# A change to a kernel

A Trainium2 kernel in Tile. Each change is traced through the code before it is run; then its result is given, and at the end why.

## The reference

~~~python
import numpy as np
import jax
import jax.numpy as jnp
def _softmax(x, axis=-1):
    return jax.nn.softmax(x, axis=axis)
def _gelu(x):
    return jax.nn.gelu(x, approximate=True)
def _silu(x):
    return jax.nn.silu(x)
def _sigmoid(x):
    return jax.nn.sigmoid(x)
def _layernorm(x, axis=-1, eps=1e-5):
    m = jnp.mean(x, axis=axis, keepdims=True)
    v = jnp.var(x, axis=axis, keepdims=True)
    return (x - m) / jnp.sqrt(v + eps)
def _scatter_add(tgt, idx, src, axis=0):
    return tgt.at[idx].add(src)
def _segment_sum(src, seg, n):
    return jax.ops.segment_sum(src, seg, n)
kernel_name = 'mk_adj_preln_d2_adj_512_c6f238'
def setup_inputs(seed: int = 0):
    np.random.seed(seed)
    _w = jnp.asarray
    def _rec_inputs():
        import jax
        import jax.numpy as jnp
        _gk = jax.random.key(seed)
        x = -0.0002928 + 1 * jax.random.normal(jax.random.fold_in(_gk, 1), (64, 256, 512), jnp.float32)
        _a = jax.random.bernoulli(jax.random.fold_in(_gk, 2), 0.015625, (64, 256, 256))
        _a = jnp.logical_or(_a, jnp.swapaxes(_a, -1, -2))
        _a = jnp.logical_or(_a, jnp.eye(256, dtype=bool))
        adj = _a
        return x, adj
    x, adj = _rec_inputs()
    def _L0_gnn_setup():
        import jax, jax.numpy as jnp
        import numpy as np
        HEAD_NUM = 8
        THRESHOLD = 0.1
        NEG = -10000000000.0
        COS_EPS = 1e-08
        B, S, D = (8, 1024, 512)
        D_OUT = 512
        key = jax.random.key(seed)
        ks = jax.random.split(key, 12)
        embs = jax.random.normal(ks[0], (B, S, D), dtype=jnp.float32)
        lengths = jax.random.randint(ks[1], (B,), S // 2, S + 1)
        pad = jnp.arange(S)[None, :] >= lengths[:, None]
        score_mask = pad[:, :, None] | pad[:, None, :]
        sc = 1.0 / np.sqrt(D)
        mk = lambda k, shp: jax.random.normal(k, shp, dtype=jnp.float32) * sc
        return {'embs': embs, 'score_mask': score_mask, 'map_w': mk(ks[2], (D, D)), 'map_b': jnp.zeros((D,), jnp.float32), 'q_w': mk(ks[3], (D, D)), 'q_b': jnp.zeros((D,), jnp.float32), 'k_w': mk(ks[4], (D, D)), 'k_b': jnp.zeros((D,), jnp.float32), 'gcn_map_w': mk(ks[5], (D_OUT, D)), 'gcn_map_b': jnp.zeros((D_OUT,), jnp.float32), 'gcn_W': jax.random.normal(ks[6], (D_OUT // HEAD_NUM, D_OUT // HEAD_NUM), dtype=jnp.float32) * (1.0 / np.sqrt(D_OUT // HEAD_NUM))}
    _L0_gnn_all = _L0_gnn_setup()
    _L0_gnn_in = {k: v for k, v in _L0_gnn_all.items() if k in ('map_w', 'map_b', 'q_w', 'q_b', 'k_w', 'k_b', 'gcn_map_w', 'gcn_map_b', 'gcn_W', )}
    del _L0_gnn_all
    def _L1_gnn_setup():
        import jax, jax.numpy as jnp
        import numpy as np
        QUERY_DIM = 512
        HEADS = 4
        DIM_HEAD = 64
        INNER = HEADS * DIM_HEAD
        B, N = (4, 2048)
        key = jax.random.key(seed)
        ks = jax.random.split(key, 6)
        s = 1.0 / np.sqrt(QUERY_DIM)
        x = jax.random.normal(ks[0], (B, N, QUERY_DIM), dtype=jnp.float32)
        adjacency_mask = jax.random.randint(ks[1], (B, N, N), 0, 2) > 0
        Wq = jax.random.normal(ks[2], (QUERY_DIM, INNER), dtype=jnp.float32) * s
        Wk = jax.random.normal(ks[3], (QUERY_DIM, INNER), dtype=jnp.float32) * s
        Wv = jax.random.normal(ks[4], (QUERY_DIM, INNER), dtype=jnp.float32) * s
        Wo = jax.random.normal(ks[5], (INNER, QUERY_DIM), dtype=jnp.float32) * (1.0 / np.sqrt(INNER))
        bo = jnp.zeros((QUERY_DIM,), dtype=jnp.float32)
        return {'x': x, 'adjacency_mask': adjacency_mask, 'Wq': Wq, 'Wk': Wk, 'Wv': Wv, 'Wo': Wo, 'bo': bo}
    _L1_gnn_all = _L1_gnn_setup()
    _L1_gnn_in = {k: v for k, v in _L1_gnn_all.items() if k in ('Wq', 'Wk', 'Wv', 'Wo', 'bo', )}
    del _L1_gnn_all
    return {
        "x": x,
        "adj": adj,
        "L0_gnn_map_w": _L0_gnn_in["map_w"],
        "L0_gnn_map_b": _L0_gnn_in["map_b"],
        "L0_gnn_q_w": _L0_gnn_in["q_w"],
        "L0_gnn_q_b": _L0_gnn_in["q_b"],
        "L0_gnn_k_w": _L0_gnn_in["k_w"],
        "L0_gnn_k_b": _L0_gnn_in["k_b"],
        "L0_gnn_gcn_map_w": _L0_gnn_in["gcn_map_w"],
        "L0_gnn_gcn_map_b": _L0_gnn_in["gcn_map_b"],
        "L0_gnn_gcn_W": _L0_gnn_in["gcn_W"],
        "L1_gnn_Wq": _L1_gnn_in["Wq"],
        "L1_gnn_Wk": _L1_gnn_in["Wk"],
        "L1_gnn_Wv": _L1_gnn_in["Wv"],
        "L1_gnn_Wo": _L1_gnn_in["Wo"],
        "L1_gnn_bo": _L1_gnn_in["bo"],
    }
def reference(x, adj, L0_gnn_map_w, L0_gnn_map_b, L0_gnn_q_w, L0_gnn_q_b, L0_gnn_k_w, L0_gnn_k_b, L0_gnn_gcn_map_w, L0_gnn_gcn_map_b, L0_gnn_gcn_W, L1_gnn_Wq, L1_gnn_Wk, L1_gnn_Wv, L1_gnn_Wo, L1_gnn_bo):
    import jax
    import jax.numpy as jnp
    def _L0_gnn_ref(embs, score_mask, map_w, map_b, q_w, q_b, k_w, k_b, gcn_map_w, gcn_map_b, gcn_W):
        import jax, jax.numpy as jnp
        import numpy as np
        HEAD_NUM = 8
        THRESHOLD = 0.1
        NEG = -10000000000.0
        COS_EPS = 1e-08
        B, S, D = (8, 1024, 512)
        D_OUT = 512
        b, s, d = embs.shape
        h, dk = (HEAD_NUM, d // HEAD_NUM)
        sm = score_mask[:, None, :, :]
        keep = (~sm[..., 0:1]).astype(embs.dtype)
        m = embs @ map_w.T + map_b
        sem = m.reshape(b, s, h, dk).transpose(0, 2, 1, 3)
        norm = jnp.maximum(jnp.linalg.norm(sem, axis=-1, keepdims=True), COS_EPS)
        n = sem / norm
        cos = jnp.einsum('bhsd,bhtd->bhst', n, n)
        cos = cos * (~sm).astype(cos.dtype)
        cos_adj = (cos > THRESHOLD).astype(embs.dtype)
        q = (m @ q_w.T + q_b).reshape(b, s, h, dk).transpose(0, 2, 1, 3)
        k = (m @ k_w.T + k_b).reshape(b, s, h, dk).transpose(0, 2, 1, 3)
        scores = jnp.einsum('bhsd,bhtd->bhst', q, k) / jnp.sqrt(jnp.asarray(dk, embs.dtype))
        scores = jnp.where(sm, NEG, scores)
        p_attn = jax.nn.softmax(scores, axis=-1) * keep
        adj = cos_adj * p_attn
        hk = gcn_map_w.shape[0] // h
        sem_h = (embs @ gcn_map_w.T + gcn_map_b).reshape(b, s, h, hk).transpose(2, 0, 1, 3)
        adj_h = adj.transpose(1, 0, 2, 3)
        Ax = jnp.einsum('hbst,hbtd->hbsd', adj_h, sem_h)
        AxW = Ax @ gcn_W.T
        denom = adj_h.sum(-1, keepdims=True) + 1.0
        out = jax.nn.relu(AxW / denom)
        out = out.transpose(1, 2, 0, 3).reshape(b, s, h * hk)
        return out
    def _L1_gnn_ref(x, adjacency_mask, Wq, Wk, Wv, Wo, bo):
        import jax, jax.numpy as jnp
        import numpy as np
        QUERY_DIM = 512
        HEADS = 4
        DIM_HEAD = 64
        INNER = HEADS * DIM_HEAD
        B, N = (4, 2048)
        scale = DIM_HEAD ** (-0.5)
        def split_heads(t):
            b, n, _ = t.shape
            return t.reshape(b, n, HEADS, DIM_HEAD).transpose(0, 2, 1, 3)
        q = split_heads(x @ Wq)
        k = split_heads(x @ Wk)
        v = split_heads(x @ Wv)
        sim = jnp.einsum('bhid,bhjd->bhij', q, k) * scale
        neg = -jnp.finfo(sim.dtype).max
        sim = jnp.where(adjacency_mask[:, None, :, :], sim, neg)
        attn = jax.nn.softmax(sim, axis=-1)
        out = jnp.einsum('bhij,bhjd->bhid', attn, v)
        out = out.transpose(0, 2, 1, 3).reshape(x.shape[0], x.shape[1], INNER)
        return out @ Wo + bo
    h = jnp.maximum(_layernorm(x, axis=-1), 0.0)
    x = x + _L0_gnn_ref(h, adj, L0_gnn_map_w, L0_gnn_map_b, L0_gnn_q_w, L0_gnn_q_b, L0_gnn_k_w, L0_gnn_k_b, L0_gnn_gcn_map_w, L0_gnn_gcn_map_b, L0_gnn_gcn_W)
    h = jnp.maximum(_layernorm(x, axis=-1), 0.0)
    x = x + _L1_gnn_ref(h, adj, L1_gnn_Wq, L1_gnn_Wk, L1_gnn_Wv, L1_gnn_Wo, L1_gnn_bo)
    return x
~~~

## The kernel

This version passes the check below. Parts that the changes do not touch are left out, as marked.

~~~python
from contextlib import ExitStack
import concourse.bass as bass
import concourse.tile as tile
from concourse import mybir
from concourse.masks import make_identity
from concourse._compat import with_exitstack
F32 = mybir.dt.float32
BF16 = mybir.dt.bfloat16
I32 = mybir.dt.int32
U8 = mybir.dt.uint8
AF = mybir.ActivationFunctionType
ALU = mybir.AluOpType
AX = mybir.AxisListType
BIG = 2.0 ** 100
LN_EPS = 1e-5
COS_EPS = 1e-8
# ... lines 17 to 28 stand in the diff
            nc.scalar.dma_start(out=self.gt[j * DH:(j + 1) * DH, j * DH:(j + 1) * DH], in_=a["gcn_WT"])
        self.gb = const.tile([P, D // P], F32, name="gb")
        nc.scalar.dma_start(out=self.gb, in_=a["gcn_map_b"].rearrange("(c p) -> p c", p=P))
        self.ident_b = const.tile([P, P], BF16, name="ident_b")
        nc.vector.tensor_copy(self.ident_b, self.ident)
        self.ones = const.tile([P, DH], F32, name="ones")
        nc.vector.memset(self.ones, 1.0)
        self.blk32 = const.tile([P, 32], F32, name="blk32")
        nc.vector.memset(self.blk32, 0.0)
        self.sel = const.tile([P, 2, P], F32, name="sel")
        for j in range(2):
            nc.vector.memset(self.blk32[j * DH:(j + 1) * DH, j * 16:(j + 1) * 16], 1.0)
            for k in range(2):
# ... lines 42 to 48 stand in the diff
        t = self.const.tile([128, ap.shape[0] // 128, ap.shape[1]], F32, name=name)
        self.nc.gpsimd.dma_start(out=t, in_=ap.rearrange("(c p) f -> p c f", p=128))
        return t
    def load_seven(self, key, name):
# ... lines 53 to 59 stand in the diff
    def finish_seven(self, t):
        sub = self.nc.vector.tensor_sub
        sub(t[:, 5], t[:, 2], t[:, 3])
        sub(t[:, 3], t[:, 3], t[:, 0])
        sub(t[:, 4], t[:, 2], t[:, 3])
        sub(t[:, 6], t[:, 1], t[:, 4])
    def load_b(self, key, name):
        ap = self.a[key]
        t = self.const.tile([128, ap.shape[0] // 128], F32, name=name)
        self.nc.scalar.dma_start(out=t, in_=ap.rearrange("(c p) -> p c", p=128))
        return t
    def load_rest(self):
        self.wq, self.bq = self.load_seven("q_wT", "wq"), self.load_b("q_b", "bq")
        self.wk, self.bk = self.load_seven("k_wT", "wk"), self.load_b("k_b", "bk")
        self.wv1 = self.load_w("Wv", "wv1")
        self.wq1, self.wk1 = self.load_w("Wq", "wq1"), self.load_w("Wk", "wk1")
        self.wo1 = self.load_w("Wo", "wo1")
        bo = self.a["bo"]
        self.bo_b = self.const.tile([128, bo.shape[0]], F32, name="bo_b")
        self.nc.gpsimd.dma_start(out=self.bo_b, in_=bass.AP(tensor=bo.tensor, offset=bo.offset,
                                                            ap=[[0, 128], [1, bo.shape[0]]]))
    def load_folded(self, gws):
# ... lines 82 to 101 stand in the diff
    x, adj = a["x"], a["adj"]
    B, S, D = x.shape
    P, DH = 128, 64
    H0, NKC = D // DH, D // P
    INNER = a["Wq"].shape[1]
    NIC = INNER // P
    NT = S // P
    SCALE = DH ** -0.5
    io = ctx.enter_context(tc.tile_pool(name="io", bufs=4))
    sb2 = ctx.enter_context(tc.tile_pool(name="sb2", bufs=2))
    sb1 = ctx.enter_context(tc.tile_pool(name="sb1", bufs=1))
    small = ctx.enter_context(tc.tile_pool(name="small", bufs=4))
    ring = ctx.enter_context(tc.tile_pool(name="ring", bufs=8, space=bass.MemoryType.PSUM))
# ... lines 115 to 117 left out
    def bank(name, shape=(P, 2, S), dtype=F32):
        return ring.tile(list(shape), dtype, tag="bank", name=name)
    class Graph:
        pass
    def load(i):
        g = Graph()
        g.i, g.last, g.e, g.d = i, i == B - 1, {}, {}
        g.xs = io.tile([P, NT, D], F32, tag="xs", name=f"xs{i}")
        nc.sync.dma_start(out=g.xs, in_=x_t[i])
        g.ad = io.tile([P, NT, S], U8, tag="ad", name=f"ad{i}", bufs=3)
        nc.sync.dma_start(out=g.ad, in_=adj_t[i])
        return g
    def moments(g, tag):
        st = small.tile([P, NT, 6], F32, tag="st", name=f"st{tag}")
        g.mv = small.tile([P, NT, 2], F32, tag="mv", name=f"mv{tag}")
# ... lines 133 to 135 left out
        g.rs = small.tile([P, NT], F32, tag="rs", name=f"rs{tag}")
        nc.vector.tensor_scalar_add(g.rs, g.mv[:, :, 1], LN_EPS)
    def deviations(g):
        nc.scalar.activation(g.rs, g.rs, AF.Sqrt)
        nc.vector.reciprocal(g.rs, g.rs)
    def normalized(g, tag):
        g.xn = []
        for t in range(NT):
            xn = sb2.tile([P, D], F32, tag="xn", name=f"xn{tag}_{t}")
            nc.vector.tensor_scalar(xn, g.xs[:, t, :], g.mv[:, t, 0:1], g.rs[:, t:t + 1],
# ... lines 146 to 152 stand in the diff
                nc.tensor.transpose(p[:, c, :], xn[:, c * P:(c + 1) * P], w.ident)
            nc.scalar.activation(hT[:, :, t * P:(t + 1) * P], p, AF.Relu)
        return hT
    def features_first(wt, src, ms, name):
        p = bank(name)
        nk = wt.shape[1]
        for n, m in enumerate(ms):
            for c in range(nk):
                nc.tensor.matmul(p[:, n, :], wt[:, c, m * P:(m + 1) * P], src[:, c, :],
# ... lines 162 to 251 stand in the diff
        nc.vector.tensor_scalar_max(g.rn, p, COS_EPS * COS_EPS)
    def spread(g):
        ps = [bank(f"p_b{g.i}_{h}") for h in range(2)]
        for k in range(2):
            for h in range(2):
                r = slice(h * DH, (h + 1) * DH)
                nc.tensor.matmul(ps[h][:, k, :], w.sel[r, k, :], g.rn[r, :], start=True, stop=True)
        g.nT = sb1.tile([P, NKC, S], F32, tag="nT", name=f"nT{g.i}")
        for h in range(2):
            c = slice(2 * h, 2 * h + 2)
# ... lines 262 to 271 stand in the diff
            for s in range(2):
# ... lines 273 to 284 stand in the diff
                                           op0=ALU.is_gt, op1=ALU.mult)
    def halves(e, name):
        d = sb2.tile([P, 2, S], F32, tag="d", name=f"d{name}", bufs=6)
        nc.gpsimd.tensor_add(d, e[:, :, :S], e[:, :, S:])
        return d
    def weighed(av, n, vs, q, h0):
        for j in range(NT):
# ... lines 292 to 295 left out
        far(co, g.e[c])
        if not g.last:
            for j in range(NT):
                nc.gpsimd.tensor_add(g.d[c], g.d[c], g.e[c][:, :, j * S:(j + 1) * S])
    def values(g, n):
        av = bank(f"av{g.i}_{n}")
        for c in (2 * n, 2 * n + 1):
# ... lines 303 to 309 stand in the diff
                parts = [g.d[c][:, s, :]]
# ... lines 311 to 337 stand in the diff
    def values1(b):
        av = bank(f"av1_{b.i}")
        for c in range(NIC):
            weighed(av, c, b.v, b.e1[c], 2 * c)
        b.avs1 = sb1.tile([P, NIC, S], F32, tag="avs1", name=f"avs1_{b.i}")
        nc.scalar.copy(b.avs1, av)
    def sums1(b):
        zb = bank(f"zb{b.i}")
        for c in range(NIC):
            for s in range(2):
                parts = [b.e1[c][:, s, j * S:(j + 1) * S] for j in range(NT)] if b.last else [b.d1[c][:, s, :]]
                for m, part in enumerate(parts):
                    nc.tensor.matmul(zb[s * DH:(s + 1) * DH, c, :], w.ones, part,
                                     start=(m == 0), stop=(m == len(parts) - 1))
# ... lines 352 to 376 stand in the diff
                co[c] = products(g.nT, g.nT, c, f"co{i}_{c}")
            if b and c == 1:
                sc = [products(b.k1T, b.q1T, k, f"sc1_{b.i}_{k}") for k in range(NIC)]
# ... lines 380 to 398 stand in the diff
        if b:
            values1(b)
            sums1(b)
# ... lines 402 to 408 stand in the diff
        if nx:
            p_n = norms(nx)
# ... lines 411 to 417 stand in the diff
        if nx:
            next(k)
            lengths(nx, p_n)
        if g:
            moments(g, f"1_{i}")
        if nx:
            next(k)
        if g:
            deviations(g)
        if n2:
            deviations(n2)
        if g:
# ... lines 430 to 435 stand in the diff
            nc.sync.dma_start(out=out_t[b.i], in_=b.xs)
        if i + 3 < B:
            graphs[i + 3] = load(i + 3)
        if g:
            hT = turned(g, f"1_{i}")
# ... lines 441 to 447 stand in the diff
        if g:
            g.v = sb1.tile([P, NT, INNER], F32, tag="v", name=f"v{i}")
            p = bank(f"p_v{i}", [P, NT, INNER])
            for t in range(NT):
                for c in range(NKC):
                    nc.tensor.matmul(p[:, t, :], hT[:, c, t * P:(t + 1) * P], w.wv1[:, c, :],
                                     start=(c == 0), stop=(c == NKC - 1))
            nc.scalar.copy(g.v, p)
            g.q1T = sb1.tile([P, NIC, S], F32, tag="q1T", name=f"q1T{i}")
            g.k1T = sb1.tile([P, NIC, S], F32, tag="k1T", name=f"k1T{i}")
# ... lines 458 to 466 stand in the diff
        graphs.update({n: load(n) for n in range(1, min(3, B))})
        w.load_rest()
        def first(n):
            edges(graphs[n])
# ... lines 471 to 493 stand in the diff
            period(i)
@with_exitstack
def general_path(ctx, tc, a, w, out):
    nc = tc.nc
    x, adj = a["x"], a["adj"]
    B, S, D = x.shape
    P, DH = 128, 64
    H0, NKC = D // DH, D // P
    INNER = a["Wq"].shape[1]
    H1, NIC = INNER // DH, INNER // P
    NT = S // P
    SCALE = DH ** -0.5
# ... lines 506 to 511 stand in the diff
    small = ctx.enter_context(tc.tile_pool(name="gsmall", bufs=4))
    ps2 = ctx.enter_context(tc.tile_pool(name="gps2", bufs=2, space=bass.MemoryType.PSUM))
    ps1 = ctx.enter_context(tc.tile_pool(name="gps1", bufs=4, space=bass.MemoryType.PSUM))
    blk = one.tile([P, P], F32, tag="gblk", name="gblk")
    nc.vector.memset(blk, 0.0)
    for j in range(P // DH):
        nc.vector.memset(blk[j * DH:(j + 1) * DH, j * DH:(j + 1) * DH], 1.0)
# ... lines 519 to 521 left out
    def bank(name, shape):
        return ps1.tile(shape, F32, tag="gbank", name=name)
    def norm_relu_T(xs, tag):
        hT = one.tile([P, NKC, S], F32, tag="ghT", name=f"ghT{tag}")
        for t in range(NT):
            st = small.tile([P, 6], F32, tag="gst", name=f"gst{tag}_{t}")
            mv = small.tile([P, 2], F32, tag="gmv", name=f"gmv{tag}_{t}")
            rs = small.tile([P, 1], F32, tag="grs", name=f"grs{tag}_{t}")
# ... lines 530 to 533 left out
            nc.vector.reciprocal(rs, rs)
            xn = two.tile([P, D], F32, tag="gxn", name=f"gxn{tag}_{t}")
            nc.vector.tensor_scalar(xn, xs[:, t, :], mv[:, 0:1], rs, op0=ALU.subtract, op1=ALU.mult)
            p = bank(f"gp_t{tag}_{t}", [P, NKC, P])
            for c in range(NKC):
                nc.tensor.transpose(p[:, c, :], xn[:, c * P:(c + 1) * P], w.ident)
            nc.scalar.activation(hT[:, :, t * P:(t + 1) * P], p, AF.Relu)
        return hT
    def features_first(wt, src, m, name):
        p = bank(name, [P, S])
        nk = wt.shape[1]
        for c in range(nk):
            nc.tensor.matmul(p, wt[:, c, m * P:(m + 1) * P], src[:, c, :], start=(c == 0), stop=(c == nk - 1))
        return p
    def tokens_first(wt, src, t, name):
        nk, width = wt.shape[1], wt.shape[2]
        p = bank(name, [P, width])
        for c in range(nk):
            nc.tensor.matmul(p, src[:, c, t * P:(t + 1) * P], wt[:, c, :], start=(c == 0), stop=(c == nk - 1))
        return p
    def exp_scores(neg, qT, kT, t, c0, name, sums=None):
        sc = ps2.tile([P, 2, 2, S], F32, tag="gsc", name=f"gsc{name}")
        for s in range(2):
            nc.tensor.matmul(sc[:, s], w.ident_b, neg[:, t:t + 1, :].to_broadcast([P, 2, S]),
                             start=True, stop=False)
        for i in range(2):
            for s in range(2):
                nc.tensor.matmul(sc[:, s, i, :], qT[s * DH:(s + 1) * DH, c0 + i, t * P:(t + 1) * P],
                                 kT[s * DH:(s + 1) * DH, c0 + i, :], start=False, stop=(i == 1))
        mx = small.tile([P, 2, 2], F32, tag="gmx", name=f"gmx{name}")
        nc.vector.tensor_reduce(mx, sc, AX.X, ALU.max)
        nc.vector.tensor_scalar_mul(mx, mx, -SCALE)
        e = two.tile([P, 2, 2, S], F32, tag="ge", name=f"ge{name}")
        for s in range(2):
            for i in range(2):
                j = 2 * i + s
                nc.scalar.activation(e[:, s, i, :], sc[:, s, i, :], AF.Exp, bias=mx[:, s, i:i + 1], scale=SCALE,
                                     accum_out=None if sums is None else sums[:, j:j + 1])
        return e
    def mix(e, v, h0, name):
        eT = two.tile([P, 2, 2, NT, P], F32, tag="geT", name=f"geT{name}")
        for s in range(2):
            p = bank(f"gp_eT{name}_{s}", [P, 2, NT, P])
            for i in range(2):
                for k in range(NT):
                    nc.tensor.transpose(p[:, i, k, :], e[:, s, i, k * P:(k + 1) * P], w.ident)
            nc.vector.tensor_copy(eT[:, s], p)
        av = bank(f"gp_av{name}", [P, 4, DH + 1])
        for i in range(2):
            for s in range(2):
                j = 2 * i + s
                for k in range(NT):
# ... lines 586 to 591 stand in the diff
        ad = one.tile([P, NT, S], U8, tag="gad", name="gad")
        nc.sync.dma_start(out=ad, in_=adj_t[:, bass.ds(b * NT, NT), :])
        neg0 = one.tile([P, NT, S], BF16, tag="gneg0", name="gneg0")
        nc.gpsimd.tensor_scalar(neg0, ad, -BIG, 0.0, op0=ALU.mult, op1=ALU.add)
        neg1 = one.tile([P, NT, S], BF16, tag="gneg1", name="gneg1")
        nc.gpsimd.tensor_scalar(neg1, ad, -1.0, BIG, op0=ALU.add, op1=ALU.mult)
        keep = one.tile([P, NT], F32, tag="gkeep", name="gkeep")
        nc.gpsimd.tensor_scalar(keep, ad[:, :, 0], -1.0, 1.0, op0=ALU.mult, op1=ALU.add)
        hT = norm_relu_T(xs, "0")
# ... lines 601 to 612 stand in the diff
            sq = two.tile([P, S], F32, tag="gsq", name=f"gsq{m}")
            nc.gpsimd.tensor_mul(sq, mT[:, m, :], mT[:, m, :])
            p = bank(f"gp_n{m}", [P, S])
            nc.tensor.matmul(p, blk, sq, start=True, stop=True)
            rn = two.tile([P, S], F32, tag="grn", name=f"grn{m}")
            nc.vector.tensor_scalar_max(rn, p, COS_EPS * COS_EPS)
            nc.scalar.activation(rn, rn, AF.Sqrt)
            nc.vector.reciprocal(rn, rn)
            nc.gpsimd.tensor_mul(nT[:, m, :], mT[:, m, :], rn)
        qT = one.tile([P, NKC, S], F32, tag="gqT", name="gqT")
        kT = one.tile([P, NKC, S], F32, tag="gkT", name="gkT")
        for m in range(NKC):
            p = features_first(wq, mT, m, f"gp_q{m}")
            nc.scalar.activation(qT[:, m, :], p, AF.Identity, bias=w.bq[:, m:m + 1])
            p = features_first(wk, mT, m, f"gp_k{m}")
            nc.vector.tensor_scalar_add(kT[:, m, :], p, w.bk[:, m:m + 1])
        for t in range(NT):
            for g in range(H0 // 4):
                name = f"0_{t}_{g}"
                zs = small.tile([P, 4], F32, tag="gzs", name=f"gzs{name}")
                e = exp_scores(neg0, qT, kT, t, 2 * g, name, sums=zs)
# ... lines 634 to 639 left out
                nc.vector.scalar_tensor_tensor(e, co, THRESHOLD, e, op0=ALU.is_gt, op1=ALU.mult)
                av = mix(e, sem, 4 * g, name)
                r = small.tile([P, 4], F32, tag="gr", name=f"gr{name}")
                nc.vector.scalar_tensor_tensor(r, av[:, :, DH], keep[:, t:t + 1], zs, op0=ALU.mult, op1=ALU.add)
                nc.vector.reciprocal(r, r)
                nc.vector.tensor_scalar_mul(r, r, keep[:, t:t + 1])
                o = two.tile([P, 4, DH], F32, tag="go", name=f"go{name}")
                nc.vector.scalar_tensor_tensor(o, av[:, :, :DH], 0.0, r[:, :, None].to_broadcast([P, 4, DH]),
                                               op0=ALU.max, op1=ALU.mult)
                xg = xs[:, t, g * 4 * DH:(g + 1) * 4 * DH]
                nc.gpsimd.tensor_add(xg, xg, o.rearrange("p h d -> p (h d)"))
        hT = norm_relu_T(xs, "1")
# ... lines 652 to 663 left out
        for t in range(NT):
# ... lines 665 to 675 left out
            oT = two.tile([P, NIC, P], F32, tag="goT", name=f"goT{name}")
# ... lines 677 to 704 left out
):
# ... lines 706 to 708 left out
    P = 128
    const = ctx.enter_context(tc.tile_pool(name="const", bufs=1))
    w = Weights(nc, const, a)
    B = x.shape[0]
    chk = const.tile([P, B, 4], F32, name="chk")
# ... lines 714 to 716 left out
    with tc.tile_pool(name="fps", bufs=1, space=bass.MemoryType.PSUM) as psum:
        nc.vector.tensor_single_scalar(chk, chk, SUM_MAX, op=ALU.is_le)
# ... lines 719 to 731 left out
def kernel(**inputs):
# ... lines 733 to 739 left out
    for name in _INS:
# ... lines 741 to 743 left out
        args.append(nc.dram_tensor(f"in_{name}_dram", a.shape, _mybir.dt.from_np(a.dtype), kind="ExternalInput").ap())
# ... lines 745 to 749 left out
~~~

## The check

Each version is built for the chip and then run in the instruction-level simulator with its race detector on. The run must end, and the outputs must be finite and agree with the reference within bounds. A version can fail by a data race, a semaphore race, a deadlock, NaN or inf, wrong values, a read of memory that it has not written, or a refusal by the build. The simulator fills memory that was never written with NaN and refuses most reads of bytes that still belong to an earlier tile. Tile gives a tile its slot at its first write; tiles of one tag take their slots in the order in which the code first writes them, while other ready work may be reordered; a deadlock over slots is found when the kernel is built.

## Change 1, to the kernel above

~~~diff
--- before.py
+++ after.py
@@ -17,12 +17,13 @@
 THRESHOLD = 0.1
 SUM_MAX = 2.0 ** 60
 class Weights:
+    BLOCKS = ((0, 0), (1, 0), (1, 1), (0, 1))
     def __init__(self, nc, const, a):
         P, D, DH = 128, a["x"].shape[2], 64
         self.nc, self.const, self.a = nc, const, a
         self.ident = const.tile([P, P], F32, name="ident")
         make_identity(nc, self.ident)
-        self.wm, self.bm = self.load_w("map_wT", "wm"), self.load_b("map_b", "bm")
+        self.wm, self.bm = self.load_seven("map_wT", "wm"), self.load_b("map_b", "bm")
         self.gt = const.tile([P, P], F32, name="gt")
         nc.vector.memset(self.gt, 0.0)
         for j in range(2):
@@ -42,7 +43,11 @@
                 r = 32 * k + 16 * j
                 nc.vector.tensor_add(self.sel[:, k, j * DH:(j + 1) * DH], self.ident[:, r:r + 1].to_broadcast([P, DH]),
                                      self.ident[:, r + DH:r + DH + 1].to_broadcast([P, DH]))
-        self.wc = const.tile([P, D // P, D], F32, name="wc")
+        self.two = const.tile([P, 2, 32], F32, name="two")
+        nc.vector.memset(self.two, 0.0)
+        for n in range(2):
+            nc.vector.memset(self.two[:, n, n:n + 1], 1.0)
+        self.wc = const.tile([P, 7, D // P // 2, D // 2], F32, name="wc")
         self.bc = const.tile([P, D], F32, name="bc")
     def load_w(self, key, name):
         ap = self.a[key]
@@ -53,7 +58,7 @@
         ap = self.a[key]
         half = ap.shape[0] // 2
         t = self.const.tile([128, 7, half // 128, half], F32, name=name)
-        for n, (i, j) in enumerate(((0, 0), (1, 0), (1, 1), (0, 1))):
+        for n, (i, j) in enumerate(self.BLOCKS):
             block = ap[i * half:(i + 1) * half, j * half:(j + 1) * half]
             self.nc.gpsimd.dma_start(out=t[:, n], in_=block.rearrange("(c p) f -> p c f", p=128))
         return t
@@ -82,20 +87,28 @@
         gw = self.a["gcn_map_w"].rearrange("(c p) f -> p c f", p=128)
         for k, t in enumerate(gws):
             self.nc.gpsimd.dma_start(out=t, in_=gw[:, 2 * k:2 * k + 2, :])
-    def fold(self, gws, gbb, bank):
+    def fold(self, gws, bank, put):
         nc, P = self.nc, 128
-        NKC = self.wc.shape[1]
+        NKC = self.gb.shape[1]
+        for c in range(NKC):
+            p = bank(f"p_wc{c}", [P, NKC * P])
+            for k in range(NKC):
+                nc.tensor.matmul(p[:, k * P:(k + 1) * P], gws[k // 2][:, k % 2, c * P:(c + 1) * P], self.gt,
+                                 start=True, stop=True)
+            put(c, p)
+    def fold_bias(self, gbb, bank):
+        nc, P = self.nc, 128
+        NKC = self.gb.shape[1]
         nc.vector.tensor_copy(gbb, self.gb[:, :, None].to_broadcast([P, NKC, P]))
         p = bank("p_bc", [P, NKC * P])
         for k in range(NKC):
             nc.tensor.matmul(p[:, k * P:(k + 1) * P], gbb[:, k, :], self.gt, start=True, stop=True)
         nc.vector.tensor_copy(self.bc, p)
-        for c in range(NKC):
-            p = bank(f"p_wc{c}", [P, NKC * P])
-            for k in range(NKC):
-                nc.tensor.matmul(p[:, k * P:(k + 1) * P], gws[k // 2][:, k % 2, c * P:(c + 1) * P], self.gt,
-                                 start=True, stop=True)
-            nc.vector.tensor_copy(self.wc[:, c, :], p)
+    def put_seven(self, c, p):
+        i, k = divmod(c, self.wc.shape[2])
+        half = self.wc.shape[3]
+        for j in range(2):
+            self.nc.vector.tensor_copy(self.wc[:, self.BLOCKS.index((i, j)), k, :], p[:, j * half:(j + 1) * half])
 @with_exitstack
 def fast_path(ctx, tc, a, w, chk, out):
     nc = tc.nc
@@ -146,7 +159,7 @@
                                     op0=ALU.subtract, op1=ALU.mult)
             g.xn.append(xn)
     def turned(g, tag):
-        hT = sb2.tile([P, NKC, S], F32, tag="hT", name=f"hT{tag}")
+        hT = sb1.tile([P, NKC, S], F32, tag="hT", name=f"hT{tag}")
         for t, xn in enumerate(g.xn):
             p = bank(f"p_t{tag}_{t}", [P, NKC, P])
             for c in range(NKC):
@@ -162,90 +175,91 @@
                                  start=(c == 0), stop=(c == nk - 1))
         return p
     HC = NKC // 2
-    def left_factors(src, name):
+    def left_factors(src, tag, name):
         a = [src[:, HC * k:HC * (k + 1), t * P:(t + 1) * P] for t in range(2) for k in range(2)]
-        ss = sb1.tile([P, 4, HC, P], F32, tag="ss", name=f"ss{name}")
+        ss = sb1.tile([P, 4, HC, P], F32, tag=tag, name=f"{tag}{name}")
         nc.gpsimd.tensor_add(ss[:, 0], a[2], a[3])
         nc.gpsimd.tensor_sub(ss[:, 1], ss[:, 0], a[0])
         nc.gpsimd.tensor_sub(ss[:, 2], a[0], a[2])
         nc.gpsimd.tensor_sub(ss[:, 3], a[1], ss[:, 1])
         return a + [ss[:, k] for k in range(4)]
-    def seven_products(left, wt, bias, dst, name):
+    def seven_products(left, wt, bias, dst, name, tokens_first=False):
         a11, a12, a21, a22, s1, s2, s3, s4 = left
         opened = set()
         def product(p, region, block, src):
-            for f in range(HC):
-                for c in range(HC):
+            for c in range(HC):
+                if tokens_first:
+                    nc.tensor.matmul(region, src[:, c, :], wt[:, block, c, :],
+                                     start=p not in opened, stop=True, skip_group_check=True)
+                    opened.add(p)
+                    continue
+                for f in range(HC):
                     nc.tensor.matmul(region[:, f, :], wt[:, block, c, f * P:(f + 1) * P], src[:, c, :],
                                      start=p not in opened, stop=True, skip_group_check=True)
                     opened.add(p)
+        shape = [P, HC * P] if tokens_first else [P, HC, P]
         def biased(region, features, what):
-            t = sb2.tile([P, HC, P], F32, tag=f"u{what}", name=f"u{what}{name}")
+            t = sb2.tile(shape, F32, tag=f"u{what}", name=f"u{what}{name}")
+            if tokens_first:
+                nc.vector.tensor_add(t, region, bias[:, features * HC * P:(features + 1) * HC * P])
+                return t
             for f in range(HC):
                 m = HC * features + f
                 nc.scalar.activation(t[:, f, :], region[:, f, :], AF.Identity, bias=bias[:, m:m + 1])
             return t
         def out(tokens, features, x, y):
-            nc.vector.tensor_add(dst[:, HC * features:HC * (features + 1), tokens * P:(tokens + 1) * P], x, y)
-        p24 = bank(f"{name}_24", [P, 2, HC, P])
+            if tokens_first:
+                d = dst[:, tokens, HC * P * features:HC * P * (features + 1)]
+            else:
+                d = dst[:, HC * features:HC * (features + 1), tokens * P:(tokens + 1) * P]
+            nc.vector.tensor_add(d, x, y)
+        p24 = bank(f"{name}_24", [P, 2] + shape[1:])
         product("24", p24[:, 0], 1, a12)
         product("24", p24[:, 1], 6, a22)
         p2 = biased(p24[:, 0], 0, 2)
         p4 = biased(p24[:, 1], 0, 4)
         yield
-        pz = bank(f"{name}_z", [P, HC, P])
+        pz = bank(f"{name}_z", shape)
         product("z", pz, 0, a11)
         out(0, 0, pz, p2)
-        p53 = bank(f"{name}_53", [P, 2, HC, P])
+        p53 = bank(f"{name}_53", [P, 2] + shape[1:])
         product("53", p53[:, 0], 3, s1)
         product("53", p53[:, 1], 2, s4)
         p5 = biased(p53[:, 0], 1, 5)
         yield
         product("z", pz, 4, s2)
-        u4 = sb2.tile([P, HC, P], F32, tag="uu", name=f"uu{name}")
+        u4 = sb2.tile(shape, F32, tag="uu", name=f"uu{name}")
         nc.vector.tensor_add(u4, pz, p5)
         out(0, 1, p53[:, 1], u4)
         yield
         product("z", pz, 5, s3)
         out(1, 1, pz, p5)
         out(1, 0, pz, p4)
+        yield
     def edges(g):
-        g.adb = sb1.tile([P, NT, S], BF16, tag="adb", name=f"adb{g.i}")
-        nc.gpsimd.tensor_copy(g.adb, g.ad)
+        adb = sb1.tile([P, NT, S], BF16, tag="adb", name=f"adb{g.i}")
+        nc.gpsimd.tensor_scalar(adb, g.ad, -1.0, 1.0, op0=ALU.mult, op1=ALU.add)
         g.keep = small.tile([P, NT], F32, tag="keep", name=f"keep{g.i}")
-        nc.gpsimd.tensor_scalar(g.keep, g.ad[:, :, 0], -1.0, 1.0, op0=ALU.mult, op1=ALU.add)
-    def masks(g):
-        pa = bank(f"p_a{g.i}", [P, NT, S], BF16)
-        for j in range(NT):
-            for t in range(NT):
-                nc.tensor.transpose(pa[:, j, t * P:(t + 1) * P], g.adb[:, t, j * P:(j + 1) * P], w.ident_b)
-        g.mask0 = sb2.tile([P, NT * S], BF16, tag="mask0", name=f"mask0_{g.i}")
-        g.mask1 = sb2.tile([P, NT * S], BF16, tag="mask1", name=f"mask1_{g.i}", bufs=3)
-        paf = pa.rearrange("p j q -> p (j q)")
-        nc.scalar.copy(g.mask1, paf)
-        nc.scalar.activation(g.mask0, paf, AF.Copy, scale=-1.0, bias=1.0)
+        nc.gpsimd.tensor_copy(g.keep, adb[:, :, 0])
+        g.mask = sb2.tile([P, NT, S], BF16, tag="mask", name=f"mask{g.i}", bufs=3)
+        for t in range(NT):
+            nc.sync.dma_start_transpose(out=g.mask[:, :, t * P:(t + 1) * P], in_=adb[:, t, :])
     def mapped(g):
         g.mT = sb1.tile([P, NKC, S], F32, tag="mT", name=f"mT{g.i}")
-        g.sq = []
-        for n in range(NKC // 2):
-            p = features_first(w.wm, g.hT, (2 * n, 2 * n + 1), f"p_m{g.i}_{n}")
-            for m in (2 * n, 2 * n + 1):
-                nc.vector.tensor_scalar_add(g.mT[:, m, :], p[:, m - 2 * n, :], w.bm[:, m:m + 1])
-            sq = sb2.tile([P, 2, S], F32, tag="sq", name=f"sq{g.i}_{n}")
-            nc.scalar.activation(sq, g.mT[:, 2 * n:2 * n + 2, :], AF.Square)
-            g.sq.append(sq)
-        g.left = left_factors(g.mT, f"q{g.i}")
-    def messages(g, t):
-        if t == 0:
-            g.sem = sb2.tile([P, NT, D], F32, tag="sem", name=f"sem{g.i}")
-        p = bank(f"p_s{g.i}_{t}", [P, D])
-        for c in range(NKC):
-            nc.tensor.matmul(p, g.hT[:, c, t * P:(t + 1) * P], w.wc[:, c, :], start=(c == 0), stop=(c == NKC - 1))
-        nc.vector.tensor_add(g.sem[:, t, :], p, w.bc)
+        return seven_products(g.left_h, w.wm, w.bm, g.mT, f"p_m{g.i}")
+    def squares(g):
+        g.sq = sb1.tile([P, NKC, S], F32, tag="sq", name=f"sq{g.i}")
+        for n in range(2):
+            c = slice(2 * n, 2 * n + 2)
+            nc.scalar.activation(g.sq[:, c, :], g.mT[:, c, :], AF.Square)
+        g.left_m = left_factors(g.mT, "sm", g.i)
+    def messages(g):
+        g.sem = sb2.tile([P, NT, D], F32, tag="sem", name=f"sem{g.i}")
+        return seven_products(g.left_h, w.wc, w.bc, g.sem, f"p_s{g.i}", tokens_first=True)
     def norms(g):
         p = bank(f"p_n{g.i}", [P, S])
         for c in range(NKC):
-            nc.tensor.matmul(p[32 * c:32 * (c + 1), :], w.blk32, g.sq[c // 2][:, c % 2, :], start=True, stop=True)
+            nc.tensor.matmul(p[32 * c:32 * (c + 1), :], w.blk32, g.sq[:, c, :], start=True, stop=True)
         return p
     def lengths(g, p):
         g.rn = sb1.tile([P, S], F32, tag="rn", name=f"rn{g.i}")
@@ -262,10 +276,10 @@
             nc.vector.tensor_mul(g.nT[:, c, :], g.mT[:, c, :], ps[h])
     def queries(g):
         g.qT = sb1.tile([P, NKC, S], F32, tag="qT", name=f"qT{g.i}")
-        return seven_products(g.left, w.wq, w.bq, g.qT, f"p_q{g.i}")
+        return seven_products(g.left_m, w.wq, w.bq, g.qT, f"p_q{g.i}")
     def keys(g):
         g.kT = sb1.tile([P, NKC, S], F32, tag="kT", name=f"kT{g.i}")
-        return seven_products(g.left, w.wk, w.bk, g.kT, f"p_k{g.i}")
+        return seven_products(g.left_m, w.wk, w.bk, g.kT, f"p_k{g.i}")
     def products(rows, cols, c, name):
         ps = [bank(f"{name}_{s}", [P, NT, S]) for s in range(2)]
         for j in range(NT):
@@ -273,12 +287,17 @@
                 h = slice(s * DH, (s + 1) * DH)
                 nc.tensor.matmul(ps[s][:, j, :], rows[h, c, j * P:(j + 1) * P], cols[h, c, :], start=True, stop=True)
         return ps
-    def exps(ps, mask, name):
+    def exps(ps, name):
         e = sb2.tile([P, 2, NT * S], F32, tag="e", name=f"e{name}", bufs=6)
         for s, p in enumerate(ps):
             nc.scalar.activation(e[:, s, :], p.rearrange("p j q -> p (j q)"), AF.Exp, scale=SCALE)
-        nc.vector.tensor_mul(e, e, mask[:, None, :].to_broadcast([P, 2, NT * S]))
         return e
+    def masked(e, mask, edges):
+        m = mask.rearrange("p j q -> p (j q)")[:, None, :].to_broadcast([P, 2, NT * S])
+        if edges:
+            nc.vector.scalar_tensor_tensor(e, m, 0.5, e, op0=ALU.is_lt, op1=ALU.mult)
+        else:
+            nc.vector.tensor_mul(e, e, m)
     def far(ps, e):
         for s, p in enumerate(ps):
             nc.vector.scalar_tensor_tensor(e[:, s, :], p.rearrange("p j q -> p (j q)"), THRESHOLD, e[:, s, :],
@@ -303,7 +322,7 @@
             weighed(av, c - 2 * n, g.sem, g.e[c], 2 * c)
         nc.scalar.activation(g.avs[:, 2 * n:2 * n + 2, :], av, AF.Relu)
     def sums(g):
-        sm = bank(f"sm{g.i}")
+        sm = bank(f"sm{g.i}", [P, S])
         for n in range(2):
             for k in range(4):
                 c, s = 2 * n + k // 2, k % 2
@@ -311,27 +330,26 @@
                 if g.last:
                     parts += [g.e[c][:, s, j * S:(j + 1) * S] for j in range(NT)]
                 for m, part in enumerate(parts):
-                    nc.tensor.matmul(sm[32 * k:32 * (k + 1), n, :], w.ones[:, :32], part,
-                                     start=(m == 0), stop=(m == len(parts) - 1))
+                    nc.tensor.matmul(sm[32 * k:32 * (k + 1), :], w.two[:, n, :], part,
+                                     start=(n == 0 and m == 0), stop=(n == 1 and m == len(parts) - 1))
         nc.scalar.activation(g.sms, sm, AF.Copy, accum_out=chk[:, g.i, 0:1])
     def sums_back(g):
-        rt = bank(f"rt{g.i}", [P, NT, 2, P])
-        for t in range(NT):
-            for n in range(2):
-                nc.tensor.transpose(rt[:, t, n, :], g.sms[:, n, t * P:(t + 1) * P], w.ident)
-        r = small.tile([P, NT * H0], F32, tag="r", name=f"r{g.i}")
-        nc.vector.reciprocal(r, rt.rearrange("p t n (k r) -> p (t n k) r", r=32)[:, :, 0])
-        rc = small.tile([P, NT * H0], F32, tag="rc", name=f"rc{g.i}")
+        rt = bank(f"rt{g.i}", [P, NT, P])
+        for t in range(NT):
+            nc.tensor.transpose(rt[:, t, :], g.sms[:, t * P:(t + 1) * P], w.ident)
+        r = small.tile([P, NT, 2, 4], F32, tag="r", name=f"r{g.i}")
+        nc.vector.reciprocal(r, rt.rearrange("p t (k n) -> p t n k", n=32)[:, :, :2, :])
+        rc = small.tile([P, NT, 2, 4], F32, tag="rc", name=f"rc{g.i}")
         nc.scalar.activation(rc, r, AF.Copy, accum_out=chk[:, g.i, 1:2])
         g.rk = small.tile([P, NT, H0], F32, tag="rk", name=f"rk{g.i}")
         for t in range(NT):
-            nc.vector.tensor_scalar_mul(g.rk[:, t, :], r[:, t * H0:(t + 1) * H0], g.keep[:, t:t + 1])
+            nc.vector.tensor_scalar_mul(g.rk[:, t, :], r[:, t].rearrange("p n k -> p (n k)"), g.keep[:, t:t + 1])
     def heads_back(g):
         for t in range(NT):
             p = bank(f"p_l{g.i}_{t}", [P, NKC, P])
             for c in range(NKC):
                 nc.tensor.transpose(p[:, c, :], g.avs[:, c, t * P:(t + 1) * P], w.ident)
-            o = sb2.tile([P, H0, DH], F32, tag="o", name=f"o{g.i}_{t}")
+            o = sb2.tile([P, H0, DH], F32, tag="xn", name=f"o{g.i}_{t}")
             nc.vector.tensor_mul(o, p.rearrange("p c (h d) -> p (c h) d", d=DH),
                                  g.rk[:, t, :, None].to_broadcast([P, H0, DH]))
             nc.gpsimd.tensor_add(g.xs[:, t, :], g.xs[:, t, :], o.rearrange("p h d -> p (h d)"))
@@ -352,25 +370,35 @@
         b.z = sb1.tile([P, NIC, S], F32, tag="z", name=f"z{b.i}")
         nc.scalar.activation(b.z, zb, AF.Copy, accum_out=chk[:, b.i, 2:3])
     def divided(b):
-        rz = b.rz = sb1.tile([P, NIC, S], F32, tag="rz", name=f"rz{b.i}")
-        nc.vector.reciprocal(rz, b.z)
-        b.oT = sb1.tile([P, NIC, S], F32, tag="oT", name=f"oT{b.i}")
-        nc.vector.tensor_mul(b.oT, b.avs1, rz)
+        nc.vector.reciprocal(b.z, b.z)
+        nc.vector.tensor_mul(b.avs1, b.avs1, b.z)
     def result(b, t):
         p = bank(f"p_o{b.i}_{t}", [P, D])
         for c in range(NIC):
-            nc.tensor.matmul(p, b.oT[:, c, t * P:(t + 1) * P], w.wo1[:, c, :], start=(c == 0), stop=(c == NIC - 1))
+            nc.tensor.matmul(p, b.avs1[:, c, t * P:(t + 1) * P], w.wo1[:, c, :], start=(c == 0), stop=(c == NIC - 1))
         nc.vector.tensor_add(b.xs[:, t, :], p, b.xs[:, t, :])
     def period(i):
         g = graphs.get(i) if i < B else None
         b, nx, n2 = graphs.get(i - 1), graphs.get(i + 1), graphs.get(i + 2)
+        def off_edges(cs):
+            for c in cs if g else ():
+                masked(g.e[c], g.mask, edges=False)
+                g.d[c] = halves(g.e[c], f"0_{i}_{c}")
         if g:
             spread(g)
             for c in range(NKC):
-                g.e[c] = exps(products(g.kT, g.qT, c, f"sc0_{i}_{c}"), g.mask0, f"0_{i}_{c}")
-                g.d[c] = halves(g.e[c], f"0_{i}_{c}")
+                g.e[c] = exps(products(g.kT, g.qT, c, f"sc0_{i}_{c}"), f"0_{i}_{c}")
+        off_edges(range(NKC - 1))
         if nx:
-            mapped(nx)
+            m, s = mapped(nx), messages(nx)
+            next(m)
+            next(m)
+        off_edges([NKC - 1])
+        if nx:
+            next(m)
+            next(s)
+            next(m)
+            squares(nx)
         co, sc = {}, {}
         for c in range(NKC):
             if g:
@@ -380,19 +408,19 @@
             if g and c < 2:
                 far_off(g, c, co[c])
         if b:
-            b.e1 = [exps(sc[k], b.mask1, f"1_{b.i}_{k}") for k in range(NIC)]
+            b.e1 = [exps(sc[k], f"1_{b.i}_{k}") for k in range(NIC)]
+            for k in range(NIC):
+                masked(b.e1[k], b.mask, edges=True)
             if not b.last:
                 b.d1 = [halves(b.e1[k], f"1_{b.i}_{k}") for k in range(NIC)]
         if g:
             far_off(g, 2, co[2])
             far_off(g, 3, co[3])
         if nx:
-            messages(nx, 0)
+            next(s)
             q = queries(nx)
-            for _ in range(3):
-                next(q)
-            messages(nx, 1)
-            next(q, None)
+            for step in (q, q, s, q, s, q):
+                next(step)
         if n2:
             edges(n2)
             moments(n2, f"0_{n2.i}")
@@ -402,7 +430,7 @@
             divided(b)
         if g:
             g.avs = sb1.tile([P, NKC, S], F32, tag="wide", name=f"avs{i}")
-            g.sms = sb1.tile([P, 2, S], F32, tag="sms", name=f"sms{i}")
+            g.sms = sb1.tile([P, S], F32, tag="sms", name=f"sms{i}")
             values(g, 0)
             values(g, 1)
             sums(g)
@@ -411,7 +439,7 @@
             k = keys(nx)
             next(k)
         if b:
-            nc.scalar.activation(b.z, b.rz, AF.Copy, accum_out=chk[:, b.i, 3:4])
+            nc.scalar.activation(b.z, b.z, AF.Copy, accum_out=chk[:, b.i, 3:4])
         if g:
             sums_back(g)
             heads_back(g)
@@ -430,6 +458,7 @@
             normalized(g, f"1_{i}")
         if nx:
             nc.scalar.activation(nx.rn, nx.rn, AF.Sqrt)
+        nc.scalar.activation(spare, spare, AF.Exp)
         if b:
             for t in range(NT):
                 result(b, t)
@@ -441,7 +470,7 @@
             for t in range(NT):
                 nc.gpsimd.tensor_add(g.xs[:, t, :], g.xs[:, t, :], w.bo_b)
         if nx:
-            next(k, None)
+            next(k)
             nc.vector.reciprocal(nx.rn, nx.rn)
         if n2:
             normalized(n2, f"0_{n2.i}")
@@ -458,9 +487,13 @@
             nc.scalar.copy(g.q1T, features_first(w.wq1, hT, range(NIC), f"p_q1{i}"))
             nc.scalar.copy(g.k1T, features_first(w.wk1, hT, range(NIC), f"p_k1{i}"))
         if n2:
-            masks(n2)
-            n2.hT = turned(n2, f"0_{n2.i}")
+            normal_input(n2)
+    def normal_input(g):
+        g.hT = turned(g, f"0_{g.i}")
+        g.left_h = left_factors(g.hT, "sh", g.i)
     with tc.manual_schedule():
+        spare = small.tile([P, 1], F32, tag="spare", name="spare", bufs=1)
+        nc.vector.memset(spare, 0.0)
         graphs = {0: load(0)}
         gws = [sb2.tile([P, 2, D], F32, tag="e", name=f"gw{k}", bufs=6) for k in range(2)]
         w.load_folded(gws)
@@ -471,23 +504,28 @@
             moments(graphs[n], f"0_{n}")
             deviations(graphs[n])
             normalized(graphs[n], f"0_{n}")
-            masks(graphs[n])
-            graphs[n].hT = turned(graphs[n], f"0_{n}")
+            normal_input(graphs[n])
         first(0)
+        w.finish_seven(w.wm)
         g = graphs[0]
-        mapped(g)
-        w.fold(gws, sb2.tile([P, NKC, P], F32, tag="o", name="gbb"), bank)
-        for t in (w.wq, w.wk):
-            w.finish_seven(t)
+        m = mapped(g)
+        next(m)
+        next(m)
+        next(m)
+        w.fold(gws, bank, w.put_seven)
+        next(m)
+        squares(g)
+        w.fold_bias(sb2.tile([P, NKC, P], F32, tag="xn", name="gbb"), bank)
+        w.finish_seven(w.wc)
         p_n = norms(g)
         lengths(g, p_n)
         nc.scalar.activation(g.rn, g.rn, AF.Sqrt)
         nc.vector.reciprocal(g.rn, g.rn)
-        messages(g, 0)
-        messages(g, 1)
-        q, k = queries(g), keys(g)
-        for step in (q, k) * 4:
-            next(step, None)
+        for t in (w.wq, w.wk):
+            w.finish_seven(t)
+        q, k, s = queries(g), keys(g), messages(g)
+        for step in (s,) * 4 + (q, k) * 4:
+            next(step)
         if B > 1:
             first(1)
         for i in range(B + 1):
@@ -506,6 +544,11 @@
     one = ctx.enter_context(tc.tile_pool(name="gone", bufs=1))
     wq = one.tile([P, NKC, D], F32, tag="gwq", name="gwq")
     nc.sync.dma_start(out=wq, in_=a["q_wT"].rearrange("(c p) f -> p c f", p=P))
+    wm = one.tile([P, NKC, D], F32, tag="gwm", name="gwm")
+    nc.sync.dma_start(out=wm, in_=a["map_wT"].rearrange("(c p) f -> p c f", p=P))
+    wc = one.tile([P, NKC, D], F32, tag="gwc", name="gwc")
+    gws = [one.tile([P, 2, D], F32, tag=f"ggw{k}", name=f"ggw{k}") for k in range(2)]
+    w.load_folded(gws)
     wk = one.tile([P, NKC, D], F32, tag="gwk", name="gwk")
     nc.sync.dma_start(out=wk, in_=a["k_wT"].rearrange("(c p) f -> p c f", p=P))
     two = ctx.enter_context(tc.tile_pool(name="gtwo", bufs=2))
@@ -586,6 +629,7 @@
                     nc.tensor.matmul(av[:, j, :], eT[:, s, i, k, :], v[:, k, h0 + j, :],
                                      start=(k == 0), stop=(k == NT - 1))
         return av
+    w.fold(gws, bank, lambda c, p: nc.vector.tensor_copy(wc[:, c, :], p))
     with tc.For_i(0, B) as b:
         xs = one.tile([P, NT, D], F32, tag="gxs", name="gxs")
         nc.sync.dma_start(out=xs, in_=x_t[:, bass.ds(b * NT, NT), :])
@@ -601,12 +645,12 @@
         mT = one.tile([P, NKC, S], F32, tag="gmT", name="gmT")
         nT = one.tile([P, NKC, S], F32, tag="gnT", name="gnT")
         for m in range(NKC):
-            p = features_first(w.wm, hT, m, f"gp_m{m}")
+            p = features_first(wm, hT, m, f"gp_m{m}")
             nc.vector.tensor_scalar_add(mT[:, m, :], p, w.bm[:, m:m + 1])
         sem = one.tile([P, NT, H0, DH + 1], F32, tag="gsem", name="gsem")
         nc.gpsimd.memset(sem[:, :, :, DH:], 1.0)
         for t in range(NT):
-            p = tokens_first(w.wc, hT, t, f"gp_s{t}")
+            p = tokens_first(wc, hT, t, f"gp_s{t}")
             nc.vector.tensor_add(sem[:, t, :, :DH], p.rearrange("p (h d) -> p h d", d=DH),
                                  w.bc.rearrange("p (h d) -> p h d", d=DH))
         for m in range(NKC):
~~~

### Trace

**Step 1. Inventory.**
- `Weights`: `wm` becomes seven blocks. `wc` becomes `[P,7,2,256]`. `two` is new.
- `fold` splits into `fold`, `fold_bias` and `put_seven`.
- `hT` moves to `sb1`. `left_factors` gets tags `sm` and `sh`.
- `seven_products`: c becomes the outer loop, `tokens_first` and a fourth yield are added.
- `edges` builds `1-ad` and transposes it by DMA into `mask` (3 slots); `masks` goes.
- `mapped` and `messages` become generators; `squares` is new.
- `exps` loses its mask; `masked` is added.
- `sums` uses one `[P,S]` bank; `sums_back` re-indexes it; `o` moves to tag `xn`.
- `divided` works in place, and so does the later copy of `b.z`.
- `period` is re-ordered; `spare` gets an `Exp` each period.
- The general path gets its own `wm`, `wc` and `gws`.

**Step 2. Space.** Does the fast path fit?
- Const: four seven-block tensors 57344, four layer-1 weights 16384, `bc` and `bo_b` 4096, `chk` 1024, the rest about 3072. Total 81920.
- `io`: 16384+1536=17920.
- `sb2`: xn 4096, four u tags 8192, mask 3072, e 24576, d 12288, sem 8192. Total 60416.
- `sb1`: nine of 4096, three of 1024, five of 2048. Total 50176.
- `small` is about 1440.

The sum is 211872 bytes against about 212,800. The change is +12288 (`wm`, `wc`), +4096 (second factors), +288, −4096 (hT), −2048 (masks), −4096 (o), −4096 (rz, oT), −1024 (sms), a net +1312. It fits with about 900 to spare; the left-out lines near `chk` could hold small tiles only within that.

**Step 3. Folded weight.** Is every block of `wc` written? For c=0..3, `divmod(c,2)` gives (0,0),(0,1),(1,0),(1,1), and j=0,1 picks blocks 0/3 for i=0 and 1/2 for i=1. `finish_seven(w.wc)` then fills 5, 3, 4 and 6 before the first `next(s)`. `bc` is written by `fold_bias` before `messages`; the general path reads it later from const.

**Step 4. `seven_products`.** With c outside, the first matmul (c=0,f=0) starts and clears the bank's bits. f=1 finds clear bits and overwrites; c=1 adds. The Trainium skill's PSUM page states that a matmul without `first_mm` overwrites where the bit is clear. For tokens first, `src[:, c, :]` is 128x128 and the moving operand has 256 columns, giving `[P,256]`. Biases land as 0 in p2 and p4, 1 in p5; each output quarter gets its bias once.

**Step 5. Generator counts and slots.** Per period m takes 2+1+1 nexts, s takes 1+1+2, q 4, k 4. Each meets exactly the four yields. u4 of m is live when s writes its own: two slots. u5 of s is live with u5 of q: two slots. At co[3] the live banks are sc 4, co2 2, co3 2, which is eight; s has only its released p24 behind it. No cycle.

**Step 6. Single-buffered tiles.** nx's `hT` and `sh` are last read in the fourth `next(s)`; `turned(g, "1_i")` and `normal_input(n2)` write later. `mT` of g is last read in `spread(g)`, before `mapped(nx)`. `sm` of g ended with the previous k. Tag `xn`: `o` follows the last period's `normal_input`, and `normalized(n2)` follows `turned(g)`.

**Step 7. Mask.** `adb` is bf16 `1-ad`. Query chunk t, transposed, fills `mask[:, :, t*128...]` with keys on partitions, assuming out[p,j,q]=in[q,128j+p]. Layer 0 multiplies by it; layer 1 uses `is_lt 0.5`, which selects ad=1. Both match the reference. With three slots, `edges(n2)` needs slot i-1, whose last reader `masked(b.e1...)` is earlier. All transposes issue from sync, one stream, with 2-byte data, 128 partitions and a 256-byte offset.

**Step 8. Sums.** `w.two[:, n, :]` has column n at one, so quadrant k row 32k+n holds head 4n+k. The start at n=0 clears only quadrant k; the n=1 pass adds zeros to row 32k and the sum to row 32k+1. Four groups stay open in one bank but in different quadrants, which the PSUM page calls independent. `sums_back` takes n<2 in (n k) order, which is head order; the zero rows are never inverted. How a group check treats these is not stated.

**Step 9. In-place `z`.** The reciprocal, the multiply into `avs1`, then the Copy with `accum_out` are in code order on the same bytes; Tile tracks those dependencies. `result` reads `avs1` afterwards.

**Step 10. `spare`.** Who writes it, and with what? `nc.vector.memset(spare, 0.0)` runs once before the loop. `nc.scalar.activation(spare, spare, AF.Exp)` runs in every period, unconditionally, with no reset. Period 0 gives 1, period 1 2.718, period 2 15.15, period 3 about 3.8e6. Period 4 takes exp of 3.8e6, above fp32's range (about e^88.7): inf. Then exp(inf)=inf through period 64, since B=64 gives 65 periods. No printed line reads `spare` into an output, so outputs stay right; yet an inf is made in an intermediate on every schedule. The surrounding fast path keeps its own values finite, so this is a new kind of value.

**Step 11. General path.** `wm` and `gws` are loaded there; `fold` writes all four rows of `wc` before the loop with one 2 KiB bank each. `w.gt` is still intact in const. About 24 KiB more is used, in pools that lack the fast path's e and d.

**Step 12. Weighing.** Algebra, slots and dependencies close. The one certain anomaly is the fed-back `Exp`, which reaches inf in the fifth period. It harms no output, so it matters only if non-finite intermediates are caught. The lesser risks are the tight space and the open groups in `sums`. The forecast is a stop on inf on the way.

Verdict before the run: it produces NaN or inf (chance of passing: 32 in 100).

### Result

The version produced NaN or inf.

~~~text
NonfiniteError: dt.float32@spare_114_set:[[1, 128], [1, 1]]_acted has 128 nonfinite elements, 100%
~~~

## Trying a fix

Step 10 of the trace found this fault. The message's `spare_114_set` with shape [1, 128] is that step's `spare`, and its 128 nonfinite elements are all the partitions. A repair can bound the fed-back value while keeping an `Exp` at that place.

~~~diff
--- before.py
+++ after.py
@@ -459,5 +459,5 @@
         if nx:
             nc.scalar.activation(nx.rn, nx.rn, AF.Sqrt)
-        nc.scalar.activation(spare, spare, AF.Exp)
+        nc.scalar.activation(spare, spare, AF.Exp, scale=-1.0)
         if b:
             for t in range(NT):
~~~

With `scale=-1.0` the value goes from 0 to 1, then 0.368, then 0.692, and settles near 0.567, so no period can overflow. The tile, the engine, the function and the dependencies stay, and no space is added. The build and the first periods, with the quadrant groups of `sums`, evidently got past their checks. What remains is a fault that the early stop hid: a late race, the last period's `g.last` branches, or wrong values. Chance of passing: 85 in 100.

The patched version passed the check.

The run confirms that with `scale=-1.0` the check passes; it was not run on a chip. The patch cures the fault: `spare` still feeds itself, but every value after the first `Exp` lies above 0 and at most 1. It gives up no overlap and no part of the change, and no other printed activation of this kind needs mending. The cause's "shape [1, 128]" is false: in `[[1, 128], [1, 1]]` that pair is a step of 1 and a count of 128 partitions.

## Why change 1 failed

The deciding rule comes from the message: a nonfinite activation result stops the run, even in scratch. Before the change there was no `spare`, so no printed activation of this kind took its own output from one period to the next.

No printed line reads `spare` into an output, and the Trainium skill's ScalarE page gives +Inf to +Inf for exp. As far as the printed lines show, the inf would therefore leave a chip's results alone (not run); only the checker objects.

The trace in hindsight. The forecast was right, and Step 10 decided it; recomputing its chain gives the same values.

Step 6 is false in "nx's `hT` and `sh` are last read in the fourth `next(s)`". Only `sh` is, through `s3`. The last `hT` slice read is `a11`, in the second `next(s)`. The conclusion about the later write to `hT` stands.

Step 2 recounts to 211872 bytes and +1312. Its doubt about left-out lines near `chk` is settled by the patched version, which needs the same space and builds. That pass also settles Step 8's doubt about the group check and the transpose layout that Step 7 assumed, as far as this check goes. Step 12 left open whether nonfinite intermediates are caught; the message says that this activation result is.

To carry over. When a change adds a dummy activation to a repeated period, check whether its output feeds its next input, and iterate the function over the real trip count, since a nonfinite activation result stops this check even if nothing reads it.
